# A change to a kernel

A Trainium2 kernel in raw Bass. Each change is traced through the code before it is run; then its result is given, and at the end why.

## The inputs

From the reference program:

~~~python
kernel_name = 'mk_gnn_preln_d4_gnn_r8_c6f7a5'
~~~

The reference program's inputs, by name, type and shape:

~~~text
x: float32 [6250, 96]
src: int32 [200000]
dst: int32 [200000]
edge_attr_32: float32 [200000, 32]
L0_gnn_W_in: float32 [96, 96]
L0_gnn_b_in: float32 [96]
L0_gnn_gcn_W: float32 [3, 96, 96]
L0_gnn_gcn_b: float32 [3, 96]
L0_gnn_W_out: float32 [96, 96]
L0_gnn_b_out: float32 [96]
L1_gnn_W1: float32 [96, 96]
L1_gnn_b1: float32 [96]
L1_gnn_a1: float32 [1]
L1_gnn_W2: float32 [96, 96]
L1_gnn_b2: float32 [96]
L2_gnn_mW1: float32 [128, 96]
L2_gnn_mb1: float32 [96]
L2_gnn_mW2: float32 [96, 96]
L2_gnn_mb2: float32 [96]
L2_gnn_gW1: float32 [128, 96]
L2_gnn_gb1: float32 [96]
L2_gnn_gW2: float32 [96, 1]
L2_gnn_gb2: float32 [1]
L2_gnn_uW1: float32 [192, 96]
L2_gnn_ub1: float32 [96]
L2_gnn_uW2: float32 [96, 96]
L2_gnn_ub2: float32 [96]
L2_gnn_ln_g: float32 [96]
L2_gnn_ln_b: float32 [96]
L3_gnn_qW: float32 [96, 96]
L3_gnn_kW: float32 [96, 96]
L3_gnn_vW: float32 [96, 96]
~~~

## The kernel

This version passes the check below. Parts that the changes do not touch are left out, as marked.

~~~python
from contextlib import ExitStack
import numpy as np
import concourse.bass as bass
from concourse import mybir
F32 = mybir.dt.float32
BF16 = mybir.dt.bfloat16
F16 = mybir.dt.float16
I32 = mybir.dt.int32
ALU = mybir.AluOpType
ACT = mybir.ActivationFunctionType
AX_X = mybir.AxisListType.X
N = 6250
EDGES = 200000
D = 96
ED = 32
HEADS = 4
DH = D // HEADS
P = 128
TILES = -(-N // P)
NPAD = TILES * P
FULL = N // P
REST = N - FULL * P
GRP = 4
GROUPS = -(-TILES // GRP)
CH = P
U = 14
# ... lines 27 to 35 left out
BANKS = 7
assert U == 2 * BANKS
ROOM = 16
# ... lines 39 to 62 left out
assert PER // MARK == HOMES
# ... lines 64 to 66 left out
assert SUB * LAGS <= P
DEPTH = 4
assert QG * SETS == GRPS and QG <= P and E % ROW == 0
# ... lines 70 to 72 left out
BOUNDED = ("W_in_T", "gcn_T0", "gcn_T1", "gcn_T2", "W_out_T", "L1_gnn_W1", "L1_gnn_W2")
HEADS_TOP, HEADS_UNIT = 4.0, 64.0
assert D * HEADS_TOP * HEADS_UNIT < 32768.0
HALF = (TILES + 1) // 2
DEEP = 6
assert TILES % DEEP == 1 and DEEP % 2 == 0
GW = 3 * D
BIASES = ["L0_gnn_b_in", "L0_gnn_b_out", "L1_gnn_b1", "L1_gnn_b2", "L2_gnn_mb1", "L2_gnn_gb1", "L2_gnn_mb2",
          "L2_gnn_ub1", "L2_gnn_ub2", "L2_gnn_ln_g", "L2_gnn_ln_b"]
WEIGHTS = ["W_in_T", "gcn_T0", "gcn_T1", "gcn_T2", "W_out_T", "L1_gnn_W1", "L1_gnn_W2", "mW1_x", "gW1_x",
           "L2_gnn_mW2", "uW1_x", "uW1_a", "L2_gnn_uW2", "L3_gnn_qW", "L3_gnn_kW", "L3_gnn_vW"]
C_ID, C_TRI, C_IOTA = 0, P, 2 * P
# ... lines 85 to 88 left out
C_OPEN = C_BOUND + SETS
C_SPARE = C_OPEN + 1
C_W = C_SPARE + 1
ZERO_ROW = E + 1
# ... lines 93 to 98 stand in the diff
LAG = 3
SLOTS = 4
MT = 7
CHUNKS = TILES // MT
RING = 3
assert CHUNKS * MT == TILES
# ... lines 105 to 107 left out
assert MT - GRP <= GRP and (NPAD - (GROUPS - 1) * SB) * GRP <= SB
HIGH, LOW = float(np.exp(np.float32(10.0))), float(np.exp(np.float32(-10.0)))
def shape_constants():
    c = np.zeros((P, C_W), np.float32)
    c[:, C_ID:C_ID + P] = np.eye(P)
# ... lines 113 to 121 left out
def build(nc, x, src, dst, row_heads, src_rows, dst_rows, edge_t, consts, weights, bias, gcn_b, scalars, gate_w, mg_edge, qk_w, out):
# ... lines 123 to 138 left out
    with ExitStack() as ctx:
# ... lines 140 to 145 left out
        X = sb("X", [P, TILES, D])
        H = sb("H", [P, TILES, D])
        T = sb("T", [P, TILES, D])
        VA = sb("VA", [P, TILES * (D + AW)])
        V = VA[:, 0:TILES * D].rearrange("p (t f) -> p t f", t=TILES)
        AGG = VA[:, TILES * D:].rearrange("p (t f) -> p t f", t=TILES)
        KV = VA[:, 0:TILES * 2 * D].rearrange("p (t f) -> p t f", t=TILES)
        GA = sb("GA", [P, 2 * ROOM * (GW + 2 * D)])
        G = GA[:, 0:2 * U * GW].rearrange("p (h u f) -> p h u f", h=2, u=U)
        A = GA[:, 2 * U * GW:2 * U * (GW + 2 * D)].rearrange("p (h u f) -> p h u f", h=2, u=U)
        R = sb("R", [CH, 2, U, AW])
        Mr = sb("M", [CH, ROOM, AW])
        M = Mr[:, 0:U, :]
        EA = sb("EA", [P, 2, UG, CH])
        keep = sb("keep", [CH, STEPS])
        si = [sb(f"si{h}", [CH, U], I32) for h in (0, 1)]
        di = [sb(f"di{h}", [CH, U], I32) for h in (0, 1)]
        ai = [sb(f"ai{h}", [CH, U], I32) for h in (0, 1)]
        flags = sb("flags", [CH, 4])
# ... lines 165 to 171 left out
        C = sb("C", [P, C_W])
# ... lines 173 to 175 left out
        B = sb("B", [P, len(BIASES) + 3, D])
# ... lines 177 to 186 left out
        st = sb("st", [P, 5, TILES])
# ... lines 188 to 195 left out
        a_flat = GA[:, 2 * U * GW:]
# ... lines 197 to 215 left out
        spread = ea_flat[:, 0:6 * TILES].rearrange("p (t k) -> p t k", k=6)
# ... lines 217 to 285 left out
        Vt = GA[:, NPAD:2 * NPAD].rearrange("p (t e f) -> p t e f", t=TILES, e=HEADS)
# ... lines 287 to 293 left out
        after = SLOTS * HEADS * SB
        ident_b = VA[:, after:after + P // 2].bitcast(F16)
# ... lines 296 to 346 left out
        scaled_ready = sem("scaled_ready")
# ... lines 348 to 353 left out
        stats_wanted = sem("stats_wanted")
        stats_ready = sem("stats_ready")
# ... lines 356 to 374 left out
        gelu_wanted = sem("gelu_wanted")
# ... lines 376 to 385 left out
        weighted = onehot_ready
# ... lines 387 to 393 left out
        rows_landed = [[sem(f"rows_landed{h}_{k}") for k in range(BANKS)] for h in (0, 1)]
        both_rows = [*rows_landed[0], *rows_landed[1]]
        scattered = [[both_rows[n * ACCS + a] if n * ACCS + a < 2 * BANKS else sem(f"scattered{n}_{a}")
# ... lines 397 to 401 left out
        values_cleared = sem("values_cleared")
# ... lines 403 to 405 left out
        nodes_free = sem("nodes_free")
# ... lines 407 to 423 left out
        def first(i):
# ... lines 425 to 429 left out
        def tiles(eng, body, n):
# ... lines 431 to 444 left out
        def passed(eng, s):
            eng.sem_inc(s, 1)
# ... lines 447 to 469 left out
        def tiles_of(b):
            return range(GRP * b, min(GRP * b + GRP, TILES))
# ... lines 472 to 485 left out
        def _(sp):
            def load(to, of):
                sp.dma_start(to, of).then_inc(inputs_landed, 16)
            sp.dma_start(heads_i, row_heads.unsqueeze(0).to_broadcast((QG, E // ROW))).then_inc(consts_landed, 16)
            sp.dma_start(C[:, :], consts).then_inc(consts_landed, 16)
# ... lines 491 to 495 left out
            sp.dma_start(X[:, 0:FULL, :], by_tile(x[0:FULL * P, :])).then_inc(nodes_in, 16)
            sp.dma_start(X[0:REST, FULL, :], x[FULL * P:N, :]).then_inc(nodes_in, 16)
# ... lines 498 to 514 left out
            def put_tables(k, *tables):
                for g in range(GROUPS):
                    sp.wait_ge(table_ready, (k - 1) * GROUPS + g + 1)
                    group = slice(GRP * g, min(GRP * g + GRP, TILES))
                    for to, of in tables:
                        sp.dma_start(by_tile(to)[:, group, :], of[:, group, :]).then_inc(table_stored, 16)
# ... lines 521 to 611 left out
            def masks(m):
# ... lines 613 to 615 left out
                elif m < RING:
                    sp.wait_ge(nodes_free, 2)
# ... lines 618 to 622 left out
            def put_out(k):
                sp.wait_ge(out_ready, k + 1)
                full = slice(GRP * k, min(GRP * k + GRP, FULL))
                if full.stop > full.start:
                    sp.dma_start(by_tile(out[0:FULL * P, :])[:, full, :], X[:, full, :]).then_inc(out_stored, 16)
            def attention():
                for b in range(GROUPS):
                    for c in range(CHUNKS):
                        masks(b * CHUNKS + c)
                        if c == 5 and b:
                            put_out(b - 1)
                put_out(GROUPS - 1)
                sp.dma_start(out[FULL * P:N, :], X[0:REST, FULL, :]).then_inc(out_stored, 16)
                sp.wait_ge(out_stored, 16 * GROUPS)
            def way(fast):
# ... lines 638 to 661 left out
                for k, piece in enumerate(pieces):
                    sp.wait_ge(out_ready, k + 1)
                    full = slice(piece.start, min(piece.stop, FULL))
                    sp.dma_start(by_tile(out[0:FULL * P, :])[:, full, :], X[:, full, :]).then_inc(out_stored, 16)
                sp.dma_start(out[FULL * P:N, :], X[0:REST, FULL, :]).then_inc(out_stored, 16)
# ... lines 667 to 670 left out
        def _(pool):
# ... lines 672 to 678 left out
            for k in range(SETS):
                gather(win_d[:, k, :], dst.unsqueeze(1), base_i[:, k:k + 1], dst_found)
            pool.wait_ge(finds_wanted, 3)
            for k in range(SETS):
                for j in range(SUBS):
                    n = k * SUBS + j
                    gather(win_s[:, k, j * P:(j + 1) * P], src.unsqueeze(1), runs_at[:, n:n + 1], sources_found)
            def add_biases():
                def add_bias(d):
# ... lines 688 to 691 left out
                    bias_row = B[:, len(BIASES):len(BIASES) + 1, :].to_broadcast([P, 2, D])
# ... lines 693 to 696 left out
            def sum_pass():
                pool.wait_ge(sources_landed, 16)
                pool.wait_ge(table_stored, 16 * GROUPS * 2)
                for k in range(2 * ITER):
                    for j in range(U):
                        if j % 2 == 0:
# ... lines 703 to 711 stand in the diff
                pool.wait_ge(nodes_landed, 32)
                for h in (0, 1):
                    pool.wait_ge(sums_stored[h], 16 * ITER)
# ... lines 715 to 717 left out
            def scatter_pass(n, stored):
                def gathers(h, i):
                    if not first(i):
# ... lines 721 to 746 left out
                with pool.Fori(1, ITER) as i:
                    gathers(0, i)
                    scatters(1, i + (-1))
                    gathers(1, i)
# ... lines 751 to 767 stand in the diff
                    op = pool.tensor_tensor(X[:, group, :], X[:, group, :], H[:, group, :], ALU.add)
                op.then_inc(nodes_free, 1)
                for n in range(len(STEPS_A)):
                    for pair in (0, 1):
                        e = slot[n % SLOTS][:, 2 * pair:2 * pair + 2, 0:cols_of(n)]
                        pool.wait_ge(exps_ready, 3 * n + 2 * pair + 1)
                        pool.tensor_scalar(e, e, HIGH, LOW, ALU.min, ALU.max).then_inc(clipped, 1)
            def way(fast):
                if fast:
                    add_biases()
                    sum_pass()
                    attention()
# ... lines 780 to 788 left out
        def _(pe):
            pe.wait_ge(inputs_landed, 16 * n_inputs)
            pe.wait_ge(consts_landed, 32)
            ident = C[:, C_ID:C_ID + P]
            at = {}
            def turn_limits(step):
# ... lines 795 to 800 left out
                else:
                    mm = pe.matmul(p_top[:, 2 * P:2 * P + 4], C[0:1, C_TRI:C_TRI + P], limits[0:1, 2:6], start=True,
# ... lines 803 to 949 left out
            def join_weights():
# ... lines 951 to 953 left out
                pe.transpose(p_tr[k % 2][0:D, P:2 * P], B[:, BIASES.index("L2_gnn_mb2"), :], ident).then_inc(turned, 1)
# ... lines 955 to 960 left out
            def update_nodes():
# ... lines 962 to 977 left out
                for g in range(GROUPS + 1):
                    if g < GROUPS:
                        pe.wait_ge(ends_landed[g], 16 * len(tiles_of(g)))
# ... lines 981 to 1016 left out
            def sum_pass():
                pe.wait_ge(hT_ready, at["turn"])
                pe.wait_ge(product_used, at["mm"])
                def edges(m):
# ... lines 1021 to 1023 left out
                    wait(pe, gelu_done, m - BANKS + 1)
# ... lines 1025 to 1041 left out
                pe.wait_ge(gelu_done, BANKS * BATCHES)
# ... lines 1043 to 1056 left out
            def dense_heads(h_in):
                assert at["stage"] + 1 == FAST_STAGES
                pe.wait_ge(weights_landed, 16)
                def turn(g):
                    k = at["turn"] + g
                    pe.wait_ge(nodes_ready, FAST_STAGES + g)
                    wait(pe, hT_ready, k - 1)
                    for t in tiles_of(g):
                        o = (t - GRP * g) * P
                        mm = pe.transpose(p_tr[k % 2][0:D, o:o + P], h_in[:, t, 0:D], ident)
                    mm.then_inc(turned, 1)
                turn(0)
                for g in range(GROUPS):
                    if g + 1 < GROUPS:
                        turn(g + 1)
                    k = at["turn"] + g
                    pe.wait_ge(hT_ready, k + 1)
                    wait(pe, q_ready, g - 1)
                    wait(pe, k_ready, g - 1)
                    for c in (0, 1):
                        mm = pe.matmul(p_e[2 * (g % 2) + c][:, 0:across(g)], Wqk[:, c, :], hT[:, k % 2, 0:across(g)],
                                       start=True, stop=True)
                    mm.then_inc(turned_ready, 1)
                    wait(pe, product_used, at["mm"] - 1)
                    for t in tiles_of(g):
                        o = t - GRP * g
                        mm = pe.matmul(p_mm[at["mm"] % 2][:, o * D:(o + 1) * D], hT[:, k % 2, o * P:(o + 1) * P],
                                       W[:, WEIGHTS.index("L3_gnn_vW"), :], start=True, stop=True)
                    mm.then_inc(product, 1)
                    at["mm"] += 1
                at["turn"] += GROUPS
            def attention():
# ... lines 1089 to 1145 left out
                pe.wait_ge(values_cleared, 3)
# ... lines 1147 to 1157 left out
            def way(fast):
# ... lines 1159 to 1168 left out
                for n in range(3):
                    if n:
                        dense(H, [f"gcn_T{n}"], by_group=fast and n == 1, scaled=fast)
# ... lines 1172 to 1174 left out
                dense(H, ["W_out_T"])
                dense(H, ["L1_gnn_W1"], by_group=True)
                convolution(3)
                dense(H, ["L1_gnn_W2"], scaled=fast)
                convolution(4)
                dense(H, ["mW1_x", "gW1_x"], by_group=True)
                if fast:
                    join_weights()
                dense(H, ["uW1_x"])
                if fast:
                    sum_pass()
                else:
                    scatter_pass(GATE)
                    dense(AGG, ["L2_gnn_mW2"])
                    dense(V, ["uW1_a"])
                if not fast:
                    dense(T, ["L2_gnn_uW2"])
                if fast:
                    dense_heads(H)
                    attention()
                else:
                    dense(H, ["L3_gnn_qW", "L3_gnn_kW", "L3_gnn_vW"], by_group=True)
                    scatter_pass(ATTEND)
            both_ways(pe, way)
        @block.scalar
        def _(act):
            at = {}
            def root():
                at["root"] += 1
                act.wait_ge(stats_wanted, at["root"])
                act.activation(st[:, 1, :], st[:, 0, :], ACT.Sqrt).then_inc(stats_ready, 1)
            def norm_nodes():
                act.wait_ge(stats_wanted, 1)
                for t in range(TILES):
                    op = act.activation(H[:, t, :], X[:, t, :], ACT.Square, bias=st[:, 3, t:t + 1],
                                        accum_out=st[:, 0, t:t + 1])
                op.then_inc(stats_ready, 1)
                at.update(root=1)
                root()
            def first_layer():
                act.wait_ge(stats_wanted, 3)
                def scaled(g):
                    for t in tiles_of(g):
                        op = act.activation(H[:, t, :], X[:, t, :], ACT.Relu, bias=st[:, 4, t:t + 1],
                                            scale=st[:, 2, t:t + 1])
                        if t == 0:
                            op.then_inc(stats_ready, 1)
# ... lines 1222 to 1224 left out
                for g in range(GROUPS):
# ... lines 1226 to 1233 left out
                    act.activation(hT_all[:, g * SB:g * SB + across(g)], p_mm[g % 2][0:D, 0:across(g)], ACT.Relu,
                                   bias=b_in[:, 0:1]).then_inc(product_used, 1)
            def first_part(g, mm, n):
                act.wait_ge(product_used, mm + max(g, 1) + 1)
                group = slice(GRP * g, min(GRP * g + GRP, TILES))
                act.activation(parts[:, group, 0, :], T[:, group, :], ACT.Identity, scale=scales[:, n, 0:1]
# ... lines 1240 to 1265 left out
            def move_counts():
# ... lines 1267 to 1282 left out
                def spread(d, b):
# ... lines 1284 to 1291 left out
                def take_sums(d, b):
# ... lines 1293 to 1296 left out
                    act.activation(terms[:, b, :, :].rearrange("p k f -> p (k f)"), p_tr[b][:, 0:PARTS * D],
                                   ACT.Identity, scale=dinv_s[:, bass.ds(d, 1)]).then_inc(conv_used, 1)
# ... lines 1299 to 1326 left out
            def update_nodes():
                before = at["turn"], at["mm"]
                def keep(width, cols):
                    k = at["turn"]
                    act.wait_ge(turned, k + 1)
                    if k - before[0] >= 2:
                        act.wait_ge(product, before[1] + k - before[0] - 1)
                    act.activation(hT_sums[0:width, k % 2, 0:cols], p_tr[k % 2][0:width, 0:cols], ACT.Copy
                                   ).then_inc(hT_ready, 1)
                    at["turn"] += 1
                for g in range(GROUPS + 1):
                    if g < GROUPS:
                        keep(MW, across(g))
                    if g:
                        keep(D, across(g - 1))
                    if g < GROUPS:
                        at["mm"] += 1
                        group = slice(GRP * g, GRP * g + len(tiles_of(g)))
                        act.wait_ge(product_used, at["mm"])
# ... lines 1346 to 1351 stand in the diff
                for g in range(GROUPS):
                    for t in tiles_of(g):
                        op = act.activation(H[:, t, :], V[:, t, :], ACT.Identity, bias=st[:, 4, t:t + 1],
                                            scale=st[:, 2, t:t + 1])
                        if t == 0:
                            op.then_inc(stats_ready, 1)
                    op.then_inc(scaled_ready, 1)
            def gate(n, to):
                act.wait_ge(logit_ready, n + 1)
                act.activation(to, small[:, 0, 0:U], ACT.Sigmoid, bias=sc[0:CH, 1:2]).then_inc(gate_ready, 1)
            def sum_pass():
                def gate_of(n):
                    act.wait_ge(logit_ready, n + 1)
                    act.activation(gates, small[:, 0, 0:U], ACT.Tanh, bias=half_bias, scale=0.5).then_inc(gate_ready, 1)
                for n in range(BATCHES):
                    h = n % 2
                    wait(act, sums_ready[h], n // 2)
                    for k in range(BANKS):
                        act.wait_ge(hidden_ready, BANKS * n + k + 1)
# ... lines 1371 to 1376 left out
            def scatter_pass(n):
                base = n * 2 * ITER
                def body(i):
                    for h in (0, 1):
# ... lines 1381 to 1392 left out
                            cp = act.activation(R[:, h, 4 * k:4 * k + n_u, 0:width(n)],
                                                p_c[k][0:CH, :].rearrange("p (u f) -> p u f", u=4)[:, 0:n_u, 0:width(n)],
                                                ACT.Copy)
# ... lines 1396 to 1402 stand in the diff
                        act.wait_ge(product, at["mm"] + g - 1)
# ... lines 1404 to 1414 stand in the diff
                    cols = cols_of(n)
                    e = slot[n % SLOTS][:, :, 0:cols]
                    act.wait_ge(scores_ready, 2 * n + 1)
                    wait(act, summed, n - SLOTS + 1)
                    act.activation(e[:, 0:2, :], p_pair[:, :, 0:cols], ACT.Exp, scale=HEADS_UNIT ** -2).then_inc(exps_ready, 1)
                    act.wait_ge(scores_ready, 2 * n + 2)
                    act.activation(e[:, 2, :], p_e[2][:, 0:cols], ACT.Exp, scale=HEADS_UNIT ** -2).then_inc(exps_ready, 1)
                    if b and n == FIRST_A[b] + LAG:
                        keep_heads(b - 1, n)
                    act.activation(e[:, 3, :], p_last[n % 2][:, 0:cols], ACT.Exp, scale=HEADS_UNIT ** -2).then_inc(exps_ready, 1)
                    if b and n == FIRST_A[b] + LAG - 1:
                        move_heads(b - 1)
                move_heads(GROUPS - 1)
                keep_heads(GROUPS - 1, len(STEPS_A) + LAG)
# ... lines 1429 to 1438 left out
            def way(fast):
                at.update(turn=GROUPS, mm=GROUPS, root=stats_first)
# ... lines 1441 to 1445 left out
                root()
# ... lines 1447 to 1452 left out
                root()
# ... lines 1454 to 1457 left out
                root()
# ... lines 1459 to 1465 left out
                else:
                    scatter_pass(GATE)
                    dense()
                    dense()
                    act.wait_ge(gelu_wanted, 1)
# ... lines 1471 to 1482 stand in the diff
        @block.vector
        def _(dve):
            at = {}
            nodes = [P, TILES, D]
            agg = AGG[:, :, 0:D]
            def per_node(ap):
                return ap.unsqueeze(2).to_broadcast(nodes)
            def bias_index(name):
                return BIASES.index(name) if name in BIASES else len(BIASES) + int(name)
            def per_feature(name):
                return B[:, bias_index(name), :].unsqueeze(1).to_broadcast(nodes)
            dve.memset(key_d[:, 0:LAGS], -1).then_inc(keys_cleared, 1)
            dve.memset(key_d[:, LAGS + STEPS:wide], 1 << 30).then_inc(keys_cleared, 1)
            dve.memset(X[:, FULL, :], 0.0).then_inc(bd_cleared, 1)
# ... lines 1497 to 1516 left out
            dve.tensor_reduce(st[:, 3, :], X[:, :, :], AX_X, ALU.add)
            dve.drain()
            dve.tensor_scalar(st[:, 3, :], st[:, 3, :], -1.0 / D, None, ALU.mult).then_inc(stats_wanted, 1)
# ... lines 1520 to 1547 left out
            def rsqrt(plus, times=None):
                at["root"] += 1
                if times is None:
                    dve.tensor_scalar(st[:, 0, :], st[:, 0, :], plus, None, ALU.add).then_inc(stats_wanted, 1)
                else:
                    dve.tensor_scalar(st[:, 0, :], st[:, 0, :], times, plus, ALU.mult, ALU.add).then_inc(stats_wanted, 1)
                dve.drain()
                dve.wait_ge(stats_ready, at["root"])
# ... lines 1556 to 1565 left out
            def invert_spread():
                dve.wait_ge(stats_ready, 1)
# ... lines 1568 to 1571 left out
                dve.tensor_tensor(st[:, 4, :], st[:, 3, :], st[:, 2, :], ALU.mult).then_inc(stats_wanted, 1)
# ... lines 1573 to 1621 left out
            def bound_weights(step):
                inner = limits[0:1, 0:1]
                if step == 0:
                    first = WEIGHTS.index(BOUNDED[0])
# ... lines 1626 to 1665 left out
            def prepare_lists(s):
# ... lines 1667 to 1677 left out
                dve.sem_inc(lists_ready, 1)
            def mark_pairs():
# ... lines 1680 to 1707 left out
                dve.sem_inc(conv_used, 1)
                dve.sem_inc(terms_added, 2)
# ... lines 1710 to 1731 left out
            def degrees():
# ... lines 1733 to 1741 left out
                def onehots(i):
                    for h in (0, 1):
# ... lines 1744 to 1749 left out
                        dve.tensor_tensor(hi_bits[h][:, :, 0:TILES],
                                          dst_hi[:, at_batch(i, h)].unsqueeze(2).to_broadcast([CH, U, TILES]),
                                          C[0:CH, C_IOTA:C_IOTA + TILES].unsqueeze(1).to_broadcast([CH, U, TILES]),
# ... lines 1753 to 1759 left out
                dve.tensor_copy(st[:, 4, :], p_e[2][:, 0:TILES])
                dve.memset(st[:, 0, :], 1.0)
                dve.drain()
                dve.tensor_tensor_scan(st[:, 3, :], st[:, 0, :], st[:, 4, :], 0.0, ALU.mult, ALU.add)
                dve.drain()
                dve.tensor_tensor(st[:, 3, :], st[:, 3, :], st[:, 4, :], ALU.subtract)
                dve.drain()
                dve.tensor_tensor(st[:, 3, :], st[:, 3, :], p_e[1][:, 0:TILES], ALU.add)
                dve.drain()
                dve.tensor_scalar(ends[:, :], st[:, 3, :], -1.0, 0.0, ALU.add, ALU.max)
                dve.drain()
            def measure(of, one):
                dve.bn_stats(out=spread[:, one, :].rearrange("p o k -> p (o k)"),
                             in_=of[:, one, :].rearrange("p o f -> p (o f)"))
            def measure_group(of, g):
                dve.drain()
                for t in tiles_of(g):
                    measure(of, slice(t, t + 1))
            def invert_spreads():
                evens, odds = spread[:, :, 1], spread[:, :, 4]
                dve.drain()
                dve.tensor_tensor(st[:, 3, :], evens, odds, ALU.add)
                dve.tensor_tensor(st[:, 2, :], evens, odds, ALU.subtract)
                dve.tensor_tensor(st[:, 0, :], spread[:, :, 2], spread[:, :, 5], ALU.add)
                dve.drain()
                dve.tensor_scalar(st[:, 3, :], st[:, 3, :], 0.5, None, ALU.mult)
                dve.tensor_tensor(st[:, 2, :], st[:, 2, :], st[:, 2, :], ALU.mult)
                dve.drain()
                dve.scalar_tensor_tensor(out=st[:, 0, :], in0=st[:, 2, :], scalar=D / 4.0, in1=st[:, 0, :], op0=ALU.mult,
# ... lines 1789 to 1794 stand in the diff
                                           ALU.mult)
                op.then_inc(nodes_ready, 1)
            def norm_group(g):
                group = slice(GRP * g, GRP * g + len(tiles_of(g)))
                def pair(k):
                    return st[:, k, group].unsqueeze(2).to_broadcast([P, len(tiles_of(g)), D])
                dve.tensor_tensor(H[:, group, :], X[:, group, :], pair(3), ALU.subtract)
                dve.drain()
                dve.scalar_tensor_tensor(out=H[:, group, :], in0=H[:, group, :], scalar=0.0, in1=pair(2), op0=ALU.max,
                                         op1=ALU.mult).then_inc(nodes_ready, 1)
            def split_group(g, n):
                group = slice(GRP * g, min(GRP * g + GRP, TILES))
                dve.wait_ge(cast_ready, n * GROUPS + g + 1)
                dve.scalar_tensor_tensor(out=parts[:, group, 1, :], in0=T[:, group, :], scalar=scales[:, n, 0:1],
                                         in1=parts[:, group, 0, :], op0=ALU.mult, op1=ALU.subtract).then_inc(parts_ready, 1)
# ... lines 1810 to 1824 left out
            def dense(tos, ready=False, biases=None, factor=None, base=None, table=False,
                      split=None, listed=False, ahead=None, behind=None):
                if ready:
                    dve.sem_inc(nodes_ready, 1)
                if ahead:
                    for g in range(AHEAD):
                        ahead(g)
                for g in range(GROUPS):
                    for tiles_in in bank_tiles(g, len(tos)):
                        dve.wait_ge(product, at["mm"] + 1)
                        n_t = len(tiles_in)
                        group = slice(tiles_in.start, tiles_in.stop)
# ... lines 1837 to 1853 left out
                    if table:
                        dve.drain()
                        dve.sem_inc(table_ready, 1)
# ... lines 1857 to 1876 left out
            def finish_tile(one, held, used, finish):
                sums = tile_sums
                dve.scalar_tensor_tensor(out=sums, in0=held[:, 0:D].unsqueeze(1), scalar=dinv_s[:, one], in1=T[:, one, :],
                                         op0=ALU.mult, op1=ALU.add)
                dve.drain()
                dve.scalar_tensor_tensor(out=sums, in0=held[:, D:2 * D].unsqueeze(1), scalar=dinv_s[:, one], in1=sums,
# ... lines 1883 to 1886 left out
            def adjacency(n, bias_name, finish):
                m = n - 1
                if m == 0:
                    add_feature(X[:, :, :], "L0_gnn_b_out")
                def tile(d, b, r):
# ... lines 1892 to 1895 left out
                    if n in (1, 3):
                        dve.tensor_reduce(tops[:, bass.ds(d, 1)], H[:, bass.ds(d, 1), :], AX_X, ALU.max,
# ... lines 1898 to 1910 left out
            def gated(n, hid, row, gate):
                dve.tensor_tensor(M[:, :, 0:D], hid[:, :, D:2 * D],
                                  row.unsqueeze(1).to_broadcast([CH, U, D]), ALU.mult)
                dve.drain()
                dve.tensor_reduce(small[:, 0, 0:U], M[:, :, 0:D], AX_X, ALU.add).then_inc(logit_ready, 1)
# ... lines 1916 to 1921 stand in the diff
                dve.drain()
                for n in range(BATCHES):
                    h = n % 2
                    dve.drain()
                    dve.wait_ge(gelu_done, BANKS * (n + 1))
                    hid = A[0:CH, h, :, :]
                    dve.tensor_tensor(M[:, :, 0:D], hid[:, :, D:2 * D], gate_row.unsqueeze(1).to_broadcast([CH, U, D]),
# ... lines 1929 to 1932 left out
                    dve.scalar_tensor_tensor(out=M[:, :, 0:D], in0=gates.unsqueeze(2).to_broadcast([CH, U, D]), scalar=1.0,
                                             in1=hid[:, :, 0:D], op0=ALU.add, op1=ALU.mult)
                    dve.tensor_scalar(M[:, :, D:MW], gates.unsqueeze(2), 1.0, None, ALU.add)
                    for j in range(U):
# ... lines 1937 to 1943 left out
                        op = dve.scalar_tensor_tensor(out=R[:, h, j, 0:MW], in0=before, scalar=keep[:, step:step + 1],
                                                      in1=M[:, j, 0:MW], op0=ALU.mult, op1=ALU.add)
                    op.then_inc(sums_ready[h], 1)
                for g in range(GROUPS + 1):
                    if g < GROUPS:
                        n_t = len(tiles_of(g))
# ... lines 1950 to 1954 left out
                    if g:
                        n_t = len(tiles_of(g - 1))
                        group = slice(GRP * (g - 1), GRP * (g - 1) + n_t)
                        dve.wait_ge(product, at["mm"] + 1)
                        dve.tensor_tensor(V[:, group, :], p_mm[at["mm"] % 2][:, 0:n_t * D].rearrange(
# ... lines 1960 to 1965 stand in the diff
                dve.wait_ge(lists_landed[h], (i + (n * ITER + 1)) * 32)
                dve.wait_ge(krow_landed[h], i * 16 + (n * ITER * 16 + 16))
                if not first(i):
                    dve.wait_ge(comb_ready, i * 2 + (h - 1 + n * 2 * ITER))
                wait_scattered(dve, n, i, h)
                dve.tensor_tensor(same[h], krow[:, h, :, :], key[:, :].unsqueeze(2).to_broadcast([CH, U, CH]),
                                  ALU.is_equal)
                dve.drain()
                dve.tensor_tensor(stmp, same[h],
                                  C[0:CH, C_BEFORE:C_BEFORE + CH].unsqueeze(1).to_broadcast([CH, U, CH]), ALU.mult)
                dve.drain()
                dve.tensor_reduce(small[:, 2, 0:U], stmp, AX_X, ALU.max)
                dve.tensor_scalar(small[:, 3, 0:U], key[:, :], C[0:CH, C_TRASH:C_TRASH + 1], -1.0, ALU.subtract,
# ... lines 1979 to 1983 left out
            def attend(i, h):
# ... lines 1985 to 1993 left out
                return dve.tensor_tensor(M[:, :, 0:D].rearrange("p u (e f) -> p u e f", e=HEADS),
                                         v.rearrange("p u (e f) -> p u e f", e=HEADS),
                                         M[:, :, D:AW].unsqueeze(3).to_broadcast([CH, U, HEADS, DH]), ALU.mult)
            def finish_attention(piece):
# ... lines 1998 to 2000 left out
                dve.reciprocal(weights_sum, weights_sum)
                dve.drain()
                for e in range(HEADS):
                    part = AGG[:, piece, e * DH:(e + 1) * DH]
                    dve.tensor_tensor(part, part, AGG[:, piece, D + e:D + e + 1].to_broadcast(
                        [P, piece.stop - piece.start, DH]), ALU.mult)
                dve.drain()
                dve.tensor_tensor(X[:, piece, :], X[:, piece, :], AGG[:, piece, 0:D], ALU.add).then_inc(out_ready, 1)
            def scatter_pass(n):
                dve.wait_ge(table_stored, 16 * GROUPS * (n + 1 if n < CONVS else CONVS + 2 if n == GATE else CONVS + 4))
                def body(i):
                    for h in (0, 1):
# ... lines 2013 to 2024 left out
                        dve.sem_inc(msg_ready, 1)
                        dve.sem_inc(gathered_used[h], 1)
                turns(dve, body)
                for k, piece in enumerate(pieces):
                    dve.wait_ge(acc_landed[k], 16 * ACCS * (n + 1))
                    cols = slice(piece.start * AW, piece.stop * AW)
# ... lines 2031 to 2034 left out
                        finish_attention(piece)
                if n < ATTEND:
                    dve.memset(g_flat, 0.0).then_inc(zeros_wanted, 1)
# ... lines 2038 to 2044 stand in the diff
                    for k, (to, ready) in enumerate(((qT[g][:, :, 0:across(g)], q_ready), (kT[:, :, nodes], k_ready))):
                        dve.wait_ge(firsts_ready, 2 * g + k + 1)
                        dve.scalar_tensor_tensor(out=to[:, 1, :], in0=p_e[2 * (g % 2) + k][:, 0:across(g)],
                                                 scalar=HEADS_UNIT, in1=to[:, 0, :], op0=ALU.mult,
                                                 op1=ALU.subtract).then_inc(ready, 1)
                    dve.wait_ge(product, at["mm"] + 1)
                    dve.tensor_copy(Vt[:, GRP * g:GRP * g + n_t, :, 0:DH],
# ... lines 2052 to 2059 stand in the diff
                sums = heads_t[:, 0:n_t * P].rearrange("p (t e f) -> p t e f", t=n_t, e=HEADS)
                of = X[:, GRP * b:GRP * b + n_t, :]
                dve.drain()
                if part == 0:
                    dve.wait_ge(heads_used, b + 1)
                    dve.tensor_scalar(rec[:, 0:n_t, :], sums[:, :, :, DH], 1e-8, None, ALU.add)
                if part == 1:
                    dve.reciprocal(rec[:, 0:n_t, :], rec[:, 0:n_t, :])
                if part == 2:
                    dve.tensor_tensor(done_t[:, 0:n_t, :].rearrange("p t (e f) -> p t e f", e=HEADS), sums[:, :, :, 0:DH],
                                      rec[:, 0:n_t, :].unsqueeze(3).to_broadcast([P, n_t, HEADS, DH]), ALU.mult)
                if part == 3:
                    dve.tensor_tensor(of, of, done_t[:, 0:n_t, :], ALU.add).then_inc(out_ready, 1)
            def attention():
                for n, (b, ds) in enumerate(STEPS_A):
                    dve.wait_ge(mask_ready, n + 1)
                    for pair in (0, 1):
                        e = slot[n % SLOTS][:, 2 * pair:2 * pair + 2, 0:cols_of(n)]
                        dve.wait_ge(clipped, 2 * n + pair + 1)
                        dve.tensor_tensor(e, e, p_mm[n % 2][:, 0:cols_of(n)].unsqueeze(1).to_broadcast(
                            [P, 2, cols_of(n)]), ALU.mult).then_inc(weighed, 1)
                    if b and LAG <= n - FIRST_A[b] < LAG + 4:
                        finish_heads(b - 1, n - FIRST_A[b] - LAG)
                for part in range(4):
                    finish_heads(GROUPS - 1, part)
            def way(fast):
                at.update(mm=GROUPS, root=stats_first, table=0)
# ... lines 2087 to 2119 left out
                for n in range(3):
                    convolution(n, str(n), relu_step)
                    if not fast or n:
                        dve.drain()
                        dve.sem_inc(nodes_ready, 1)
                dense([X], base=X, behind=lambda g: measure_group(X, g))
                invert_spreads()
                def prelu(of, tmp):
                    dve.tensor_scalar(tmp[:, of, :], sums_of(of), 0.0, sc[:, 0:1], ALU.min, ALU.mult)
                    dve.drain()
                    dve.scalar_tensor_tensor(out=H[:, of, :], in0=sums_of(of), scalar=0.0, in1=tmp[:, of, :],
# ... lines 2131 to 2133 left out
                dve.sem_inc(nodes_ready, 1)
                def to_x(of, tmp):
                    dve.tensor_tensor(X[:, of, :], X[:, of, :], sums_of(of), ALU.add)
                    dve.drain()
                    for one in [of] if fast else [slice(t, t + 1) for t in range(TILES)]:
                        measure(X, one)
                convolution(4, "L1_gnn_b2", to_x)
                if fast:
                    dve.sem_inc(nodes_settled, 1)
                invert_spreads()
                dense([T, V], biases=["L2_gnn_mb1", "L2_gnn_gb1"], table=True, ahead=norm_group)
# ... lines 2145 to 2152 left out
                add_feature(H[:, :, :], "L2_gnn_ub2")
                add_feature(X[:, :, :], "L2_gnn_ln_b")
                dve.drain()
                if fast:
                    sum_pass()
                    dve.sem_inc(gelu_wanted, 1)
                else:
                    scatter_pass(GATE)
                    dve.sem_inc(nodes_ready, 1)
                    gates_bias = a_flat[:, 0:TILES * D].rearrange("p (t f) -> p t f", t=TILES)
                    dve.tensor_tensor(gates_bias, per_node(AGG[:, :, D:MW].rearrange("p t f -> p (t f)")),
                                      per_feature("L2_gnn_mb2"), ALU.mult)
                    dve.drain()
                    dense([V], base=gates_bias)
                    dense([T], ready=True, base=T)
# ... lines 2168 to 2194 stand in the diff
            both_ways(dve, way)
def kernel(**inputs):
    import concourse.bacc as _bacc
    from concourse.bass_utils import run_bass_kernel_spmd as _run
# ... lines 2199 to 2208 left out
    arrays = {
# ... lines 2210 to 2215 left out
        "bias": np.stack([a[k] for k in BIASES]),
# ... lines 2217 to 2220 left out
        "qk_w": np.stack([np.pad(a[k].reshape(D, HEADS, DH), ((0, 0), (0, 0), (0, HW - DH))).reshape(D, P)
# ... lines 2222 to 2233 left out
~~~

## The check

Each version is built for the chip and then run in the instruction-level simulator with its race detector on. The run must end, and the outputs must be finite and agree with the reference within bounds. A version can fail by a data race, a semaphore race, a deadlock, NaN or inf, wrong values, a read of memory that it has not written, or a refusal by the build. The simulator fills memory that was never written with NaN and refuses most reads of bytes that still belong to an earlier tile. The race detector takes semaphore waits and drains, with what follows from them, as order. Queue order serves between TensorE's matmuls and transposes, except in the row-tile case below; on another engine it does not order a compute instruction's write after an earlier compute instruction's read, whatever the distance. It also counts as data races, when nothing orders them, two engines on one PSUM bank and 32-partition quadrant, reads included; two matmuls from different row tiles of one tiling mode into one bank and quadrant; and two Pool instructions in which different Q7 cores both read or both write the same 16 partitions, the cores being counted from each operand's start partition. A wait on an engine's compute instruction covers its earlier compute instructions. Most reads of SBUF or PSUM bytes last written under another tensor's name are refused, padding included.

## Change 1, to the kernel above

~~~diff
--- before.py
+++ after.py
@@ -93,6 +93,13 @@
 CONVS = 5
 GATE, ATTEND = CONVS, CONVS + 1
 AHEAD = 3
+EARLY = 5
+ROOT_AT = EARLY + 1
+LATE_ROOT = 3
+SCALE_AT = EARLY + 3
+SUM_AT = EARLY + 5
+LATE_SUMS = {0: (6, 7, 8), 1: (9, 10), 2: (11, 12)}
+assert SCALE_AT + EARLY <= GROUPS
 FAST_STAGES = 4 + 4 * GROUPS + 1
 HW = 32
 SB = GRP * P
@@ -703,9 +710,6 @@
                             wait(pool, hidden_ready, BANKS * (k - 2) + j // 2 + 1)
                         gather(G[0:CH, k % 2, j, 0:2 * D], table_mg, sources[:, U * k + j:U * k + j + 1],
                                rows_landed[k % 2][j // 2])
-                        if j % 2:
-                            m = 2 * U * (GW + 2 * D) + BANKS * k + j // 2
-                            pool.memset(GA[:, m:m + 1], 0.0)
                 pool.wait_ge(sums_ready[1], ITER)
                 pool.indirect_dma_start(out=run_m, out_offset=bass.IndirectOffsetOnAxis(ap=open_at[:, 0:1], axis=0),
                                         in_=R[:, 1, U - 1, :], in_offset=None, compute_op=ALU.add).then_inc(open_added, 16)
@@ -751,17 +755,17 @@
                     scatters(0, i)
                 scatters(1, ITER - 1)
             def attention():
-                pool.wait_ge(gelu_wanted, 1)
-                pool.memset(Vt[:, :, :, DH + 1:], 0.0).then_inc(values_cleared, 1)
-                pool.tensor_copy(ident_b, C[:, C_ID:C_ID + P]).then_inc(values_cleared, 1)
-                pool.drain()
-                pool.memset(Vt[:, :, :, DH:DH + 1], 1.0).then_inc(values_cleared, 1)
                 for g in range(GROUPS):
                     n_t = len(tiles_of(g))
                     group = slice(GRP * g, GRP * g + n_t)
                     pool.wait_ge(scaled_ready, g + 1)
                     pool.tensor_tensor(H[:, group, :], H[:, group, :], B[:, BIASES.index("L2_gnn_ln_g"), :].unsqueeze(1)
                                        .to_broadcast([P, n_t, D]), ALU.mult).then_inc(weighted, 1)
+                pool.wait_ge(gelu_wanted, 1)
+                pool.memset(Vt[:, :, :, DH + 1:], 0.0).then_inc(values_cleared, 1)
+                pool.tensor_copy(ident_b, C[:, C_ID:C_ID + P]).then_inc(values_cleared, 1)
+                pool.drain()
+                pool.memset(Vt[:, :, :, DH:DH + 1], 1.0).then_inc(values_cleared, 1)
                 for g in range(GROUPS):
                     group = slice(GRP * g, GRP * g + len(tiles_of(g)))
                     pool.wait_ge(nodes_ready, FAST_STAGES + g)
@@ -1346,6 +1350,20 @@
                         act.activation(T[:, group, :], T[:, group, :], ACT.Gelu).then_inc(gelu_nodes, 1)
                     if g:
                         at["mm"] += 1
+                    if g == ROOT_AT:
+                        root()
+                    if SCALE_AT <= g < SCALE_AT + EARLY:
+                        scale_group(g - SCALE_AT, first=g == SCALE_AT)
+            def scale_group(g, first):
+                if first:
+                    at["root"] += 1
+                    act.wait_ge(stats_wanted, at["root"])
+                for t in tiles_of(g):
+                    op = act.activation(H[:, t, :], V[:, t, :], ACT.Identity, bias=st[:, 4, t:t + 1],
+                                        scale=st[:, 2, t:t + 1])
+                    if first and t == GRP * g:
+                        op.then_inc(stats_ready, 1)
+                op.then_inc(scaled_ready, 1)
             def scale_nodes():
                 at["root"] += 1
                 act.wait_ge(stats_wanted, at["root"])
@@ -1396,7 +1414,7 @@
                         cp.then_inc(comb_ready, 1)
                 turns(act, body)
             def dense_heads():
-                for g in range(GROUPS):
+                def keep(g):
                     k = at["turn"]
                     act.wait_ge(turned, k + 1)
                     if g >= 2:
@@ -1404,11 +1422,21 @@
                     act.activation(hT[:, k % 2, 0:across(g)], p_tr[k % 2][0:D, 0:across(g)], ACT.Copy
                                    ).then_inc(hT_ready, 1)
                     at["turn"] += 1
+                for g in range(EARLY, EARLY + 3):
+                    scale_group(g, first=g == EARLY)
+                keep(0)
+                for g in range(GROUPS):
+                    if g + 1 < GROUPS:
+                        keep(g + 1)
                     act.wait_ge(turned_ready, g + 1)
                     act.activation(qT[g][:, 0, 0:across(g)], p_e[2 * (g % 2)][:, 0:across(g)], ACT.Identity,
                                    scale=HEADS_UNIT).then_inc(firsts_ready, 1)
                     act.activation(kT[:, 0, g * SB:g * SB + across(g)], p_e[2 * (g % 2) + 1][:, 0:across(g)], ACT.Identity,
                                    scale=HEADS_UNIT).then_inc(firsts_ready, 1)
+                    for late in range(EARLY + 3 + 2 * g, min(EARLY + 5 + 2 * g, GROUPS)):
+                        scale_group(late, first=False)
+                    if g == LATE_ROOT:
+                        root()
                 at["mm"] += GROUPS
             def attention():
                 for n, (b, ds) in enumerate(STEPS_A):
@@ -1471,12 +1499,13 @@
                     act.activation(T[:, :, :], T[:, :, :], ACT.Gelu).then_inc(gelu_nodes, 1)
                     dense()
                 root()
-                scale_nodes()
-                root()
                 if fast:
+                    root()
                     dense_heads()
                     attention()
                 else:
+                    scale_nodes()
+                    root()
                     dense(3)
                     scatter_pass(ATTEND)
             both_ways(act, way)
@@ -1789,6 +1818,46 @@
                                          op1=ALU.add)
                 dve.drain()
                 rsqrt(1e-5, 1.0 / D)
+            def ask_spread(tiles):
+                s = slice(GRP * tiles.start, min(GRP * tiles.stop, TILES))
+                evens, odds = spread[:, s, 1], spread[:, s, 4]
+                dve.drain()
+                dve.tensor_tensor(st[:, 3, s], evens, odds, ALU.add)
+                dve.tensor_tensor(st[:, 2, s], evens, odds, ALU.subtract)
+                dve.tensor_tensor(st[:, 0, s], spread[:, s, 2], spread[:, s, 5], ALU.add)
+                dve.drain()
+                dve.tensor_scalar(st[:, 3, s], st[:, 3, s], 0.5, None, ALU.mult)
+                dve.tensor_tensor(st[:, 2, s], st[:, 2, s], st[:, 2, s], ALU.mult)
+                dve.drain()
+                dve.scalar_tensor_tensor(out=st[:, 0, s], in0=st[:, 2, s], scalar=D / 4.0, in1=st[:, 0, s], op0=ALU.mult,
+                                         op1=ALU.add)
+                dve.drain()
+                at["root"] += 1
+                dve.tensor_scalar(st[:, 0, s], st[:, 0, s], 1.0 / D, 1e-5, ALU.mult, ALU.add).then_inc(stats_wanted, 1)
+                return at["root"]
+            def take_spread(tiles, asked):
+                s = slice(GRP * tiles.start, min(GRP * tiles.stop, TILES))
+                dve.wait_ge(stats_ready, asked)
+                dve.reciprocal(st[:, 2, s], st[:, 1, s])
+                dve.drain()
+                dve.tensor_tensor(st[:, 1, s], st[:, 2, s], st[:, 2, s], ALU.mult)
+                dve.drain()
+                dve.tensor_tensor(st[:, 1, s], st[:, 1, s], st[:, 0, s], ALU.mult)
+                dve.drain()
+                dve.tensor_scalar(st[:, 1, s], st[:, 1, s], -0.5, 1.5, ALU.mult, ALU.add)
+                dve.drain()
+                dve.tensor_tensor(st[:, 2, s], st[:, 2, s], st[:, 1, s], ALU.mult)
+                dve.drain()
+            def want_scaled(tiles):
+                s = slice(GRP * tiles.start, min(GRP * tiles.stop, TILES))
+                at["root"] += 1
+                dve.scalar_tensor_tensor(out=st[:, 4, s], in0=st[:, 3, s], scalar=-1.0, in1=st[:, 2, s], op0=ALU.mult,
+                                         op1=ALU.mult).then_inc(stats_wanted, 1)
+            def add_normed(g):
+                group = slice(GRP * g, GRP * g + len(tiles_of(g)))
+                dve.wait_ge(weighted, g + 1)
+                dve.tensor_tensor(X[:, group, :], X[:, group, :], H[:, group, :], ALU.add)
+                measure_group(X, g)
             def centre_tiles(g):
                 for t in tiles_of(g):
                     op = dve.tensor_scalar(H[:, t, :], X[:, t, :], st[:, 3, t:t + 1], st[:, 2, t:t + 1], ALU.subtract,
@@ -1916,6 +1985,7 @@
                 dve.wait_ge(gate_ready, n + 1)
                 dve.tensor_tensor(M[:, :, 0:D], hid[:, :, 0:D], gate.unsqueeze(2).to_broadcast([CH, U, D]), ALU.mult)
                 return dve.tensor_copy(M[:, :, D:MW], gate.unsqueeze(2))
+            early, late = range(0, EARLY), range(EARLY, GROUPS)
             def sum_pass():
                 dve.tensor_copy(gate_row, gw2[0:CH, :])
                 dve.tensor_scalar(half_bias, sc[0:CH, 1:2], 0.5, None, ALU.mult)
@@ -1960,6 +2030,13 @@
                             "p (t f) -> p t f", t=n_t), H[:, group, :], ALU.add).then_inc(product_used, 1)
                         at["mm"] += 1
                         measure_group(V, g - 1)
+                    if g == EARLY:
+                        asked = ask_spread(early)
+                    if g == SCALE_AT - 1:
+                        take_spread(early, asked)
+                        want_scaled(early)
+                    if SUM_AT <= g < SUM_AT + EARLY:
+                        add_normed(g - SUM_AT)
                 dve.drain()
             def leaders(n, i, h):
                 key = si[h] if n == ATTEND else di[h]
@@ -2038,7 +2115,7 @@
             def dense_heads():
                 for g in range(AHEAD):
                     norm_group(g)
-                dve.wait_ge(values_cleared, 3)
+                add_normed(EARLY)
                 for g in range(GROUPS):
                     n_t = len(tiles_of(g))
                     nodes = slice(g * SB, g * SB + across(g))
@@ -2052,8 +2129,18 @@
                                     p_mm[at["mm"] % 2][:, 0:n_t * D].rearrange("p (t e f) -> p t e f", t=n_t, e=HEADS)
                                     ).then_inc(product_used, 1)
                     at["mm"] += 1
-                    if g + AHEAD < GROUPS:
+                    if g + AHEAD < EARLY:
                         norm_group(g + AHEAD)
+                    for n in LATE_SUMS.get(g, ()):
+                        add_normed(n)
+                    if g == LATE_ROOT - 1:
+                        asked = ask_spread(late)
+                    if g == LATE_ROOT:
+                        take_spread(late, asked)
+                        norm_group(EARLY)
+                    if g >= LATE_ROOT and g + AHEAD < GROUPS:
+                        norm_group(g + AHEAD)
+                dve.wait_ge(values_cleared, 3)
                 dve.drain()
             def finish_heads(b, part):
                 n_t = len(tiles_of(b))
@@ -2168,27 +2255,31 @@
                     dve.sem_inc(gelu_wanted, 1)
                     dve.wait_ge(gelu_nodes, 1)
                     dense([V], ready=True, base=H, behind=lambda g: measure_group(V, g))
+                if fast:
+                    asked_late = ask_spread(late)
+                    for g in range(GROUPS + 1 - SUM_AT, EARLY):
+                        add_normed(g)
+                    asked_early = ask_spread(early)
+                    take_spread(late, asked_late)
+                    want_scaled(late)
+                    take_spread(early, asked_early)
+                    dense_heads()
+                    dve.sem_inc(nodes_free, 1)
+                    attention()
+                    return
                 invert_spreads()
                 at["root"] += 1
                 dve.scalar_tensor_tensor(out=st[:, 4, :], in0=st[:, 3, :], scalar=-1.0, in1=st[:, 2, :], op0=ALU.mult,
                                          op1=ALU.mult).then_inc(stats_wanted, 1)
                 for g in range(GROUPS):
                     group = slice(GRP * g, GRP * g + len(tiles_of(g)))
-                    if fast:
-                        dve.wait_ge(weighted, g + 1)
-                    else:
-                        dve.wait_ge(scaled_ready, g + 1)
-                        dve.tensor_tensor(H[:, group, :], H[:, group, :], B[:, bias_index("L2_gnn_ln_g"), :].unsqueeze(1)
-                                          .to_broadcast([P, len(tiles_of(g)), D]), ALU.mult)
-                        dve.drain()
+                    dve.wait_ge(scaled_ready, g + 1)
+                    dve.tensor_tensor(H[:, group, :], H[:, group, :], B[:, bias_index("L2_gnn_ln_g"), :].unsqueeze(1)
+                                      .to_broadcast([P, len(tiles_of(g)), D]), ALU.mult)
+                    dve.drain()
                     dve.tensor_tensor(X[:, group, :], X[:, group, :], H[:, group, :], ALU.add)
                     measure_group(X, g)
                 invert_spreads()
-                if fast:
-                    dense_heads()
-                    dve.sem_inc(nodes_free, 1)
-                    attention()
-                    return
                 dense([T, KV[:, :, 0:D], KV[:, :, D:2 * D]], table=True, ahead=norm_group)
                 add_to_x(H[:, :, :])
                 scatter_pass(ATTEND)
~~~

### Trace

1. Hunks in order.
- Constants: EARLY=5, ROOT_AT=6, LATE_ROOT=3, SCALE_AT=8, SUM_AT=10, LATE_SUMS. TILES=49, GROUPS=13.
- Pool sum_pass: drops one-column memsets in the GA tail.
- Pool attention: the H weighting (`scaled_ready` to `weighted`) moves ahead of the Vt and `ident_b` fills.
- Act update_nodes: adds a root at g=6 and `scale_group` at g=8..12, on V, H, st rows 2 and 4.
- Act dense_heads: late scaling, `keep` one group ahead, a root at g=3.
- Act way: `scale_nodes` is slow path only.
- DVE: `ask_spread`, `take_spread`, `want_scaled`, `add_normed` on slices of st and spread.
- DVE sum_pass and dense_heads: calls to these; the `values_cleared` wait moves to the end.
- DVE way: a new fast tail.

2. Does the index arithmetic cover every group? The assert is 8+5 <= 13, true. Act scales groups 0..4 at g=8..12. DVE calls `add_normed(g - SUM_AT)` at g=10..13, groups 0..3; the tail's `range(GROUPS + 1 - SUM_AT, EARLY)` is range(4, 5), group 4. dense_heads adds group 5, then 6,7,8, then 9,10, then 11,12. Act's late scaling does 5,6,7 first, then 8,9 at g=0, 10,11 at g=1, 12 at g=2. Each group comes once and in order, so `weighted >= g+1` means the right group.

3. Do the `stats_wanted` counts agree? With r the count before, DVE increments: early ask r+1, early want r+2, late ask r+3, early ask on X r+4, late want r+5, late ask on X r+6. Act waits: root at g=6 for r+1, first `scale_group` r+2, the common `root()` r+3, the fast `root()` r+4, `scale_group(5, first)` r+5, root at g=3 r+6. The pairing holds and each gives one `stats_ready`.

4. Is there a deadlock in dense_heads? DVE gives `norm_group` 0,1,2 first, 3 after g=0, 4 after g=1, and 5 and 6 after g=3. PE at g=3 turns group 4, which exists; at g=4 it turns group 5, given by DVE at g=3. The DVE step at g=3 waits for the root r+6, which Act reaches after `keep(4)` and its own g=3 casts, none of which needs group 5. At g=0 DVE waits for `weighted` 9, needing group 8, scaled by Act after its g=0 casts. No cycle appears.

5. Is the moved Pool block safe? Pool needs `scaled_ready` 13 before the Vt fills; Act gives the last at g=2. PE attention waits `values_cleared` 3, and DVE now waits after its loop. The DVE copies write columns 0:DH of Vt while Pool writes DH and up, so these are disjoint elements. DVE has incremented `gelu_wanted` before its own tail. Whether qT and kT alias V, still read by late scaling, is decided by left-out lines.

6. What do the sliced st rows meet? The unchanged root is `act.activation(st[:, 1, :], st[:, 0, :], ACT.Sqrt)`. It reads all 49 columns of row 0 and writes all 49 of row 1, whichever part was asked for. Early columns are 0..19, late are 20..48.

7. First root, r+1: DVE asks at g=5 and touches no st row until `take_spread(early, asked)` at g=7, which waits `stats_ready`. Between them DVE writes V, spread and product sums. The unasked late columns of row 0 hold earlier statistics, as the row is used by earlier rsqrt calls. This root closes on the `dve.wait_ge(stats_ready, asked)` line.

8. The scaling with early st rows: Act reads st rows 2 and 4 of columns 0..19 at g=8..12. DVE rewrites row 2 early in the tail's `ask_spread(early)`, after `add_normed(4)` has waited `weighted` 5, which follows `scaled_ready` 5. That is ordered.

9. The tail runs two asks before one take:
`asked_late = ask_spread(late)`
`add_normed(4)`
`asked_early = ask_spread(early)`
`take_spread(late, asked_late)`.
After the late ask gives r+3, Act may run its root, reading st row 0 columns 0..48. DVE goes on to `ask_spread(early)`, whose `dve.tensor_tensor(st[:, 0, s], spread[:, s, 2], ...)` writes row 0, columns 0..19. Does anything make that write wait for the root? The only DVE wait between is `weighted` 5, met through Act's `scale_group(4)` at g=12, which precedes the r+3 root on Act's queue. `stats_ready` is first waited for after the early ask. So Act's read of st[:, 0, 0:20] and DVE's write of the same bytes are unordered.

10. A second meeting follows. The r+4 increment lets the second root write st row 1, columns 0..48. DVE meanwhile waits only for `asked_late` (r+3) and runs `take_spread(late)`: it reads st[:, 1, 20:49] in the reciprocal, then writes and rereads those columns. The second Sqrt writes the same columns with no wait either way. DVE's wait for `asked_early` stands after `want_scaled(late)`. Depending on time, the Newton factor in row 1 could even be overwritten by a plain root. The Trainium skill's architecture overview says the engines run in parallel and synchronize only through semaphores, so neither drain on DVE orders Act here.

11. The last root, r+6: the ask is at DVE g=2, the take at g=3. Between them DVE runs the group-3 casts and copies, and no `norm_group`, since 6 is not below EARLY. No st row is written in between; that one closes at `take_spread(late, asked)`.

12. The remaining hunks: the removed Pool memsets wrote only one-column spots past A in GA; no printed line reads them. Act's `keep(g+1)` keeps the product wait one group back, which PE supplies in its group g-1 work.

13. Weighing: counts and progress hold, and the riskiest new accesses are the row-wide roots under two outstanding part asks. Steps 9 and 10 are conflicts on the same SBUF bytes between Act and DVE that no semaphore orders, on every schedule, and step 9 is met first. Wrong values would be only a consequence. The forecast is a data race on st.

Verdict before the run: it fails with a data race (chance of passing: 4 in 100).

### Result

The version failed with a data race.

~~~text
RaceCondition: Single-core race (core 0)
WRITE(st) without proper synchronization with prior op READ(st) which is Activation instruction #2201, but this WRITE is only synchronized with Activation instructions through #2200.
Prior Instruction I-43671 : ACT Activation wait:S[stats_wanted]>=9 out=[dt.float32@st_set+49:[[245, 128], [1, 49]]] in=[dt.float32@st_set:[[245, 128], [1, 49]], 0, 1, 0] func=ActivationFunctionType.Sqrt  update:S[stats_ready]++1
Current Instruction I-54677 : DVE TensorTensor out=[dt.float32@st_set:[[245, 128], [1, 20]]] in=[dt.float32@EA_set+2:[[1024, 128], [6, 20]], dt.float32@EA_set+5:[[1024, 128], [6, 20]]] op=AluOpType.add 
~~~

## Trying a fix

Step 9 found it: ACT #2201, st_set+49 from st_set, is the r+3 root reading 49 columns; I-54677 is the early ask writing 20. Taking late before asking early supplies the missing `stats_ready` order, and also closes step 10; the r+5 want stays third.

~~~diff
--- before.py
+++ after.py
@@ -2260,6 +2260,6 @@
                     for g in range(GROUPS + 1 - SUM_AT, EARLY):
                         add_normed(g)
+                    take_spread(late, asked_late)
                     asked_early = ask_spread(early)
-                    take_spread(late, asked_late)
                     want_scaled(late)
                     take_spread(early, asked_early)
~~~

The r+3 wait now precedes every early write of row 0, and the r+4 increment follows the last late access of row 1. Counts stay r+3, r+4, r+5, and Act's r+3 root needs nothing from the moved ask, so no cycle is added. The remaining risk is a hidden second fault in dense_heads, where late reads of V and spread may meet qT or kT, whose places are left out. Chance of passing: 77 in 100.

The patched version passed the check.

The pass bears out that finishing the late take before the early ask orders both conflicts; it was not run on a chip. It cures the fault but gives up two outstanding asks. Slicing `root()` is another place. The forecast's "every early write" and "last late access" hold only within the tail: `if g == EARLY:` asks earlier, and `take_spread(late, asked)` uses row 1 later. Its qT and kT risk guesses at left-out lines.

## Why change 1 failed

Two engines' accesses to the same bytes need a semaphore between them when one is a write; the check counts semaphore waits and drains, with what follows from them, as order. Before the change, `rsqrt` waited for `stats_ready` right after each request, so no `st` row was rewritten while a root was outstanding.

On a chip the reported pair alone only spoils row 1's early columns, which the next root rewrites before their take. The same full-width roots also leave the second Sqrt free to overwrite late columns during the Newton step. That could change values, depending on timing (not run).

The trace in hindsight. The forecast was right, and step 9 decided it.

Step 10's second conflict is real in the failing code. The patched version closes it by order: the late take, with its last drain, ends before the early ask gives r+4, so the second root cannot write row 1 during the Newton step. The run of the failing version stopped at the first pair, so no message showed step 10 itself.

The patched version leaves the group order and the Pool reordering of steps 2, 4 and 5 alone and keeps the pairing of step 3. Its pass supports those steps without proving each one. Step 5's qT and kT aliasing rested on left-out lines, and step 7's remark on old late statistics on partly printed ones.

To carry over. When a whole-array statistic is split into parts with two requests outstanding, check whether the other engine's instruction serving each request is narrowed too. If it is not, either finish one part's take before the next part's ask, or order the accesses by another wait, or give the parts separate rows. Otherwise a full-width read or write can meet the other part's bytes before any wait.
